# Projection phase: query, key and value bias handling, eviction split between engines, early key/value tiles and weight-load order

A Trainium2 kernel in raw Bass, reviewed for correctness before it was run.

## The reference

~~~python
import numpy as np
import jax
import jax.numpy as jnp
def _softmax(x, axis=-1):
    return jax.nn.softmax(x, axis=axis)
def _gelu(x):
    return jax.nn.gelu(x, approximate=True)
def _silu(x):
    return jax.nn.silu(x)
def _sigmoid(x):
    return jax.nn.sigmoid(x)
def _layernorm(x, axis=-1, eps=1e-05):
    m = jnp.mean(x, axis=axis, keepdims=True)
    v = jnp.var(x, axis=axis, keepdims=True)
    return (x - m) / jnp.sqrt(v + eps)
def _scatter_add(tgt, idx, src, axis=0):
    return tgt.at[idx].add(src)
def _segment_sum(src, seg, n):
    return jax.ops.segment_sum(src, seg, n)
kernel_name = 'mk_gnn_resnorm_d1_gnn_r8_258065'
def setup_inputs(seed: int=0):
    np.random.seed(seed)
    _w = jnp.asarray
    def _rec_inputs():
        import jax
        import jax.numpy as jnp
        _gk = jax.random.key(seed)
        x = -0.0003713 + 1 * jax.random.normal(jax.random.fold_in(_gk, 1), (6250, 256), jnp.float32)
        src = jax.random.randint(jax.random.fold_in(_gk, 2), (100000,), 0, 6250, jnp.int32)
        dst = jax.random.randint(jax.random.fold_in(_gk, 3), (100000,), 0, 6250, jnp.int32)
        _o = jnp.argsort(dst, stable=True)
        src = src[_o]
        dst = dst[_o]
        edge_type_5 = jax.random.randint(jax.random.fold_in(_gk, 12), (100000,), 0, 5, jnp.int32)
        return (x, src, dst, edge_type_5)
    x, src, dst, edge_type_5 = _rec_inputs()
    def _L0_gnn_setup():
        import jax, jax.numpy as jnp
        import numpy as np
        N = 6250
        E = 100000
        IN = 256
        HEADS = 4
        OUT = 64
        R = 5
        HD = HEADS * OUT
        key = jax.random.key(seed)
        ks = jax.random.split(key, 10)
        x = jax.random.normal(ks[0], (N, IN), jnp.float32)
        src = jax.random.randint(ks[1], (E,), 0, N, jnp.int32)
        dst = jax.random.randint(ks[2], (E,), 0, N, jnp.int32)
        edge_index = jnp.stack([src, dst])
        edge_type = jax.random.randint(ks[3], (E,), 0, R, jnp.int32)
        wlim = float(np.sqrt(6.0 / (IN + HD)))
        blim = float(1.0 / np.sqrt(IN))
        Wq = jax.random.uniform(ks[4], (R, IN, HD), jnp.float32, -wlim, wlim)
        Wk = jax.random.uniform(ks[5], (R, IN, HD), jnp.float32, -wlim, wlim)
        Wv = jax.random.uniform(ks[6], (R, IN, HD), jnp.float32, -wlim, wlim)
        bq = jax.random.uniform(ks[7], (R, HD), jnp.float32, -blim, blim)
        bk = jax.random.uniform(ks[8], (R, HD), jnp.float32, -blim, blim)
        bv = jax.random.uniform(ks[9], (R, HD), jnp.float32, -blim, blim)
        bias = jnp.zeros((HD,), jnp.float32)
        return {'x': x, 'edge_index': edge_index, 'edge_type': edge_type, 'Wq': Wq, 'bq': bq, 'Wk': Wk, 'bk': bk, 'Wv': Wv, 'bv': bv, 'bias': bias}
    _L0_gnn_all = _L0_gnn_setup()
    _L0_gnn_in = {k: v for k, v in _L0_gnn_all.items() if k in ('Wq', 'bq', 'Wk', 'bk', 'Wv', 'bv', 'bias')}
    del _L0_gnn_all
    return {'x': x, 'src': src, 'dst': dst, 'edge_type_5': edge_type_5, 'L0_gnn_Wq': _L0_gnn_in['Wq'], 'L0_gnn_bq': _L0_gnn_in['bq'], 'L0_gnn_Wk': _L0_gnn_in['Wk'], 'L0_gnn_bk': _L0_gnn_in['bk'], 'L0_gnn_Wv': _L0_gnn_in['Wv'], 'L0_gnn_bv': _L0_gnn_in['bv'], 'L0_gnn_bias': _L0_gnn_in['bias']}
def reference(x, src, dst, edge_type_5, L0_gnn_Wq, L0_gnn_bq, L0_gnn_Wk, L0_gnn_bk, L0_gnn_Wv, L0_gnn_bv, L0_gnn_bias):
    import jax
    import jax.numpy as jnp
    def _L0_gnn_ref(x, edge_index, edge_type, Wq, bq, Wk, bk, Wv, bv, bias):
        import jax, jax.numpy as jnp
        import numpy as np
        N = 6250
        E = 100000
        IN = 256
        HEADS = 4
        OUT = 64
        R = 5
        HD = HEADS * OUT
        scale = OUT ** (-0.5)
        Q = (jnp.einsum('nc,rch->rnh', x, Wq) + bq[:, None, :]).reshape(R, N, HEADS, OUT)
        K = (jnp.einsum('nc,rch->rnh', x, Wk) + bk[:, None, :]).reshape(R, N, HEADS, OUT)
        V = (jnp.einsum('nc,rch->rnh', x, Wv) + bv[:, None, :]).reshape(R, N, HEADS, OUT)
        src, dst = (edge_index[0], edge_index[1])
        q_i = Q[edge_type, dst]
        k_j = K[edge_type, src]
        v_j = V[edge_type, src]
        score = jnp.sum(q_i * k_j, axis=-1) * scale
        seg = dst * R + edge_type
        m = jax.ops.segment_max(score, seg, num_segments=N * R)
        e = jnp.exp(score - m[seg])
        s = jax.ops.segment_sum(e, seg, num_segments=N * R)
        alpha = e / s[seg]
        out = jax.ops.segment_sum(v_j * alpha[..., None], dst, num_segments=N)
        return out.reshape(N, HD) + bias
    edge_index = jnp.stack([src, dst])
    x = _layernorm(x + _L0_gnn_ref(x, edge_index, edge_type_5, L0_gnn_Wq, L0_gnn_bq, L0_gnn_Wk, L0_gnn_bk, L0_gnn_Wv, L0_gnn_bv, L0_gnn_bias), axis=-1)
    return x
_drawn_inputs = setup_inputs
def setup_inputs(seed=0):
    import zlib
    import numpy as np
    out = dict(_drawn_inputs(seed))
    spreads = {'L0_gnn_bias': (0.0, 0.1)}
    factors = {'L0_gnn_bq': 3.653, 'L0_gnn_bk': 8.0}
    for name, (base, spread) in spreads.items():
        noise = np.random.default_rng([zlib.crc32(name.encode()), seed]).standard_normal(out[name].shape)
        drawn = base * np.exp(spread * noise) if base else spread * noise
        out[name] = jnp.asarray(drawn.astype(out[name].dtype))
    for name, factor in factors.items():
        out[name] = (out[name] * factor).astype(out[name].dtype)
    return out
~~~

## The kernel before

This version passed the check below.

Parts that the change does not touch are left out, as marked.

~~~python
from contextlib import ExitStack
import concourse.bass as bass
from concourse import mybir
P = 128
def gnn_kernel(nc, x, src, dst, etype, Wq, bq, Wk, bk, Wv, bv, bias, out):
    f32, i32, u16, bf16 = mybir.dt.float32, mybir.dt.int32, mybir.dt.uint16, mybir.dt.bfloat16
    ALU, ACT, AX = mybir.AluOpType, mybir.ActivationFunctionType, mybir.AxisListType
    DVE, SPE, ACTE = mybir.EngineType.DVE, mybir.EngineType.SP, mybir.EngineType.Activation
    N, C = x.shape
    R = Wq.shape[0]
    H = 4
    D = C // H
    E = src.shape[0]
    KC = C // P
    NT = -(-N // P)
    LASTN = N - (NT - 1) * P
    SCALE = float(D) ** -0.5
    EPS = 1e-5
    BIG = 1.0e38
    UNITS = 3 * R
    QC = -(-R // 2)
    NOQ = NT * QC
    NO = NOQ + NT * R
    CH = 2 * C
    SRCS = 8192
    F = 1024
    FH = F // P
    T = 800
    FULL = E // T
    assert FULL * T == E and T + NT <= F and 96 < FULL <= P
    DUM = NT
    PAD = 1.9999998807907104
    HI = 8192
    DUMMY = R * SRCS
    G = 32
    NCK = -(-(E + P * NT) // (P * G))
    TT = NCK * G
    USED = -(-(E + P * NT) // P)
    SB = 4
    NSB = TT // SB
    PERC = G // SB
    AHEAD = 13
    LAG = AHEAD + 1
    ACT_TILES = SB - 1
    KL = 5
    KS = 23
    KSTEP = next(k for k in range(1, KS) if k * KL % KS == 1)
    QS = 3
    W = P + 3
    ACCW = P * NT
    N0MAX = P * NT
    assert TT - SB < USED <= TT
    RB = 32
    ROWS = -(-USED // FH)
    BLK = -(-(N * R + ROWS + ROWS * (RB - 1)) // (RB * P))
    NQ = BLK * RB
    EASE = 72
    assert F % RB == 0 and FH * P == F
    kv_tab = nc.dram_tensor("kv_tab", (R * N, 2 * C), f32).ap()
    q_tab = nc.dram_tensor("q_tab", (N * R, C), f32).ap()
    q_seg = nc.dram_tensor("q_seg", (NQ * P, C), f32).ap()
    seg_tab = nc.dram_tensor("seg_tab", (P * F // RB, RB), i32).ap()
    rel_tab = nc.dram_tensor("rel_tab", (P, F), bf16).ap()
    base_tab = nc.dram_tensor("base_tab", (P, FH), i32).ap()
# ... lines 65 to 68 left out
    NET = []
    TURNS = []
# ... lines 71 to 80 left out
    for k in range(11, 18):
# ... lines 82 to 85 left out
        for j in range(k - 11, -1, -1):
            add_layer("half", 1 << j)
        TURNS.append((len(NET), "toR", cur))
        cur = 1 - cur
        for j in range(9, -1, -1):
            add_layer("half", 1 << j)
    TURNS.append((len(NET), "last", cur))
    NET.append(("last", 0, 0, cur))
    NET.append(("last", 0, 1, cur))
    turn_at = {}
    pe_at, sort_at, ahead, seen = 9.0, 0.0, 0, 0
    OS = None
    for o in range(NO):
        pe_at += (3.7, 3.5, 1.9)[o % QC] if o < NOQ else 2.6
        if ahead < len(TURNS):
            entry, kind, _ = TURNS[ahead]
            if pe_at >= sort_at + entry - seen - 1.5:
                turn_at[o] = ahead
                turned = max(pe_at, sort_at + entry - seen) + 2
                pe_at = turned
                sort_at = turned
                seen = entry
                ahead += 1
        elif OS is None and pe_at >= sort_at + 100:
            OS = o
    OA = QC * (OS // QC + 1)
    OP = OS - 3
    assert OP not in turn_at and OP > max(turn_at)
    Z = NOQ - 3
    assert OS < OA < NOQ and Z + 15 + NCK + 4 < NO, Z
    ctx = ExitStack()
    with ctx:
        def sb(name, shape, dt=f32):
            return ctx.enter_context(nc.sbuf_tensor(name, shape, dt))
        def sem(name):
            return ctx.enter_context(nc.semaphore(name))
# ... lines 122 to 131 left out
        XF = sb("XF", [P, NCK, P + 1], bf16)
        PEN = sb("PEN", [P, P + 1], bf16)
# ... lines 134 to 139 left out
        REGION = 34394
        region = sb("region", [P, REGION])
        top = 0
        def cut(words):
            nonlocal top
            top += words
            assert top <= REGION, top
            return region[:, top - words:top]
        w_sb = cut(KC * UNITS * C).rearrange("p (k u c) -> p k u c", k=KC, c=C)
        b_sb = cut(2 * R * C)
        b3 = cut(R * C // 2)[0:3].bitcast(bf16)
        XS = 4
        x_sb = cut(XS * C).rearrange("p (s c) -> p s c", s=XS)
        stage_q = cut(2 * R * C).rearrange("p (s w) -> p s w", s=2)
        PQ = 13
        pq = cut(PQ * C).rearrange("p (s c) -> p s c", s=PQ)
        stage = cut(2 * 2 * R * C).rearrange("p (s w) -> p s w", s=2)
        bq_sb = stage[:, 1, 0:R * C]
        keys = [cut(F), cut(F)]
        lof, real, segi_w, is_head, is_tail = cut(TT), cut(TT), cut(TT), cut(TT), cut(TT)
        segi = segi_w.bitcast(i32)
        src_i, dst_i, typ_i = lof.bitcast(i32)[:, 0:T], real.bitcast(i32)[:, 0:T], segi[:, 0:T]
        signs = cut(7 * P).rearrange("p (k n) -> p k n", k=7)
        bits_i = cut(8 * P).bitcast(i32).rearrange("p (k n) -> p k n", k=8)
        part_i = cut(2).bitcast(i32)
        odd = cut(1)
        dum_i = cut(DUM).bitcast(i32)
        segp = cut(TT + 1)
        sel0, selL, shiftm, wrapm = cut(P), cut(P), cut(P), cut(P)
        iota_i = cut(W + 1).bitcast(i32)
        by_head = cut(2 * P).rearrange("p (s n) -> p s n", s=2)
        bias_in, bias_r = cut(C)[0:R], cut(C)[0:R]
        bias_hi, bias_mid, bias_lo = (cut(C // 2)[0:R].bitcast(bf16) for _ in range(3))
        ones3 = cut(P // 2)[0:3].bitcast(bf16)
        by_head_next = cut(2 * P)[0:1].rearrange("p (s n) -> p s n", s=2)
        seg_list, blk_i = cut(NQ).bitcast(i32), cut(BLK).bitcast(i32)
        cT = keys[1 - cur]
        other = keys[cur]
        nodef = other[:, 0:TT]
        XT = bits_i.rearrange("p k n -> p (k n)").bitcast(f32)[:, 0:TT + 1]
        n0f = signs.rearrange("p k n -> p (k n)")[0:1, 0:TT]
        pqf, st0, st1 = pq.rearrange("p s c -> p (s c)"), stage[:, 0, :], stage[:, 1, R * C:2 * R * C]
        rk, word, place = keys[cur], pqf[:, 0:F].bitcast(i32), pqf[:, F:2 * F].bitcast(i32)
        rel_b, base_i = pqf[:, 2 * F:2 * F + F // 2].bitcast(bf16), pqf[:, 5 * F // 2:5 * F // 2 + FH].bitcast(i32)
# ... lines 184 to 191 left out
        RING = SB * KS * C
# ... lines 193 to 197 left out
        CS = 2 * PERC
# ... lines 199 to 209 left out
        XQ = 8
# ... lines 211 to 231 left out
        sums = ctx.enter_context(nc.psum_tensor("sums", [P, 4, 512], f32))
        bank = [sums[:, i, :] for i in range(4)]
        pairs = ctx.enter_context(nc.psum_tensor("pairs", [P, 2, 512], f32))
        bank += [pairs[:, i, :] for i in range(2)]
        bank += [ctx.enter_context(nc.psum_tensor(f"bank{i}", [P, 512], f32)) for i in (6, 7)]
        qk = pairs.rearrange("p b (i w) -> p (b i) w", w=C)
        s_const = sem("s_const")
        s_pool = sem("s_pool")
        s_blank = sem("s_blank")
        s_edges = sem("s_edges")
        s_w = [sem(f"s_w{r}") for r in range(R)]
        s_wq = sem("s_wq")
        s_b, s_bq = sem("s_b"), sem("s_bq")
        s_bin, s_split, s_b3 = sem("s_bias_in"), sem("s_bias_split"), sem("s_bias_rows")
        s_bias = sem("s_bias")
        s_x = [sem(f"s_x{i}") for i in range(XS)]
        s_xT, s_xTc = sem("s_xT"), sem("s_xTc")
        s_proj, s_evA, s_evD = sem("s_proj"), sem("s_evicted_act"), sem("s_evicted_dve")
        s_ranks, s_nblk, s_prefix, s_blocks = sem("s_ranks"), sem("s_nblk"), sem("s_prefix"), sem("s_blocks")
        s_tabs, s_list, s_base = sem("s_tabs"), sem("s_list"), sem("s_base_row")
        s_pq = [sem(f"s_pq{i}") for i in range(PQ)]
        s_pqout = [sem(f"s_pqout{i}") for i in range(PQ)]
        s_kvout = [sem("s_kvout0"), sem("s_kvout1")]
        s_qout = [sem("s_qout0"), sem("s_qout1")]
        s_dve = sem("s_dve")
        s_sort, s_turn, s_back = sem("s_sort"), sem("s_turn"), sem("s_back")
# ... lines 258 to 278 left out
        class Chain:
            def __init__(self, eng, sem):
                self.eng, self.sem, self.n = eng, sem, 0
            def go(self, ins):
                self.n += 1
                ins.then_inc(self.sem, 1)
            def join(self):
                self.eng.wait_ge(self.sem, self.n)
            def __call__(self, ins):
                self.go(ins)
                self.join()
        def chunk(o):
            if o < NOQ:
                c0 = (o % QC) * CH
                return o // QC, 2 * R * C + c0, min(CH, R * C - c0)
            return (o - NOQ) // R, (o - NOQ) % R * CH, CH
        def wait_evicted(eng, o):
            if o < OA:
                eng.wait_ge(s_evA, o + 1)
            else:
                eng.wait_ge(s_evD, o - OA + 1)
        def gathered(s):
            return 16 * SB * (s // KL + 1) - (16 * (TT - USED) if s == NSB - 1 else 0)
        def spot(s):
            return KSTEP * s % KS
        def piece(s):
            c, k = (s + 1) // PERC - 1, (s + 1) % PERC
            return (c, k) if 0 <= c < NCK else (0, PERC)
        def done_chunks(j):
            done = (j - EASE) * (NO - NOQ) // NQ
            return NOQ - OA + done if done > 0 else 0
        def wait_pq_out(eng):
            for i in range(PQ):
                eng.wait_ge(s_pqout[i], 16 * len(range(i, NQ, PQ)))
        def nodes(t):
            return P if t < NT - 1 else LASTN
        def group(g):
            assert NT % 4 == 1
            k = min(4, NT - 4 * g)
            return (P if 4 * g + k < NT else LASTN), 4 * (g % 2), k
        def parts(t):
            return ((0, P),) if t < NT - 1 else ((0, LASTN // 16 * 16), (LASTN // 16 * 16, LASTN))
        block = ctx.enter_context(nc.Block())
        @block.gpsimd
        def _(pool):
            c = Chain(pool, s_pool)
# ... lines 325 to 328 left out
            diagonal(ident, 0, -1)
            c(nc.gpsimd.iota(part_i[:, 0:1], [[1, 1]], base=0, channel_multiplier=1))
            c(nc.gpsimd.iota(dum_i[:], [[1, DUM]], base=0, channel_multiplier=DUM))
            for a in range(7):
                c(nc.gpsimd.iota(bits_i[:, a, :], [[0, P >> (a + 1)], [-2, 2], [0, 1 << a]], base=1,
                                 channel_multiplier=0))
            c(nc.gpsimd.iota(bits_i[:, 7, :], [[0, P]], base=1, channel_multiplier=0))
            c(nc.gpsimd.iota(place[:], [[1, F]], base=1, channel_multiplier=0))
            c(nc.gpsimd.iota(iota_i[:, 0:W], [[1, W]], base=0, channel_multiplier=0))
            nc.gpsimd.iota(iota_i[:, W:W + 1], [[1, 1]], base=0, channel_multiplier=0).then_inc(s_const, 1)
            diagonal(sel0, 0, 0)
            diagonal(selL, 1 - P, 0)
            diagonal(shiftm, 1, -1)
            diagonal(wrapm, 1 - P, -P)
            c(nc.gpsimd.memset(ones3[:], 1.0))
            nc.gpsimd.memset(eps_t[:], EPS).then_inc(s_const, 1)
            pool.wait_ge(s_bin, 16)
            c(nc.gpsimd.tensor_copy(bias_hi[:], bias_in[:]))
            c(nc.gpsimd.tensor_tensor(bias_r[:], bias_in[:], bias_hi[:], ALU.subtract))
            c(nc.gpsimd.tensor_copy(bias_mid[:], bias_r[:]))
            c(nc.gpsimd.tensor_tensor(bias_r[:], bias_r[:], bias_mid[:], ALU.subtract))
            nc.gpsimd.tensor_copy(bias_lo[:], bias_r[:]).then_inc(s_split, 1)
            pool.wait_ge(s_ranks, 1)
            pool.dma_start(rel_tab[:, :], rel_b[:]).then_inc(s_tabs, 16)
            pool.wait_ge(s_blocks, 1)
            pool.dma_start(base_tab[:, :], base_i[:]).then_inc(s_tabs, 16)
            pool.dma_start(seg_tab.rearrange("(p b) i -> p (b i)", p=P), place[:]).then_inc(s_tabs, 16)
            pool.wait_ge(s_tabs, 48)
            pool.dma_start(base_row[:], base_tab.rearrange("p f -> (p f)")[0:TT].rearrange("(o t) -> o t", o=1)
                           ).then_inc(s_base, 16)
            for b in range(BLK):
                pool.indirect_dma_start(seg_list[:, b * RB:(b + 1) * RB], None, seg_tab,
                                        bass.IndirectOffsetOnAxis(ap=blk_i[:, b:b + 1], axis=0)).then_inc(s_list, 16)
            pool.wait_ge(s_list, 16 * BLK)
            pool.wait_ge(s_qout[0], 16 * (NT // 2 + 2))
            pool.wait_ge(s_qout[1], 16 * (NT // 2))
            for j in range(NQ):
                if done_chunks(j) > 0:
                    pool.wait_ge(s_evD, done_chunks(j))
                if j >= PQ:
                    pool.wait_ge(s_pqout[j % PQ], 16 * (j // PQ))
                pool.indirect_dma_start(pq[:, j % PQ, :], None, q_tab,
                                        bass.IndirectOffsetOnAxis(ap=seg_list[:, j:j + 1], axis=0)
                                        ).then_inc(s_pq[j % PQ], 16)
            pool.wait_ge(s_ready, 1)
            for s in range(NSB):
                if s >= KS - KL:
                    pool.wait_ge(s_agg, SB * (s - KS + KL + 1))
                if s >= KL:
                    pool.wait_ge(s_mul, 2 * (s - KL + 1))
                for i in range(SB):
                    t = s * SB + i
# ... lines 381 to 383 left out
                    pool.indirect_dma_start(ring_row[:, a:a + 2 * C], None, kv_tab,
                                            bass.IndirectOffsetOnAxis(ap=kvidx[:, t:t + 1], axis=0)
                                            ).then_inc(s_got[s % KL], 16)
            pool.wait_ge(s_bias, 16)
            for t in range(NT):
                n = nodes(t)
                pool.wait_ge(s_xf[t % XQ], 16 * (t // XQ + 1) + (16 if t == NT - 1 else 0))
                nc.gpsimd.tensor_tensor(xf[0:n, t % XQ, :], xf[0:n, t % XQ, :], bias_sb[0:n, :], ALU.add
                                        ).then_inc(s_xb, 1)
        @block.sync
        def _(sp):
            def load_x(t):
                n = nodes(t)
                sp.dma_start(x_sb[0:n, t % XS, :], x[t * P:t * P + n, :]).then_inc(s_x[t % XS], 16)
            load_x(0)
            sp.wait_ge(s_blank, 3)
            for a, v in ((src_i, src), (typ_i, etype), (dst_i, dst)):
                rows_in = v.rearrange("(p t) -> p t", t=T)
                for lo, hi in ((0, 112), (112, FULL)):
                    sp.dma_start(a[lo:hi, :], rows_in[lo:hi, :]).then_inc(s_edges, 16)
            for t in range(1, XS):
                load_x(t)
            sp.wait_ge(s_split, 1)
            for j, part in enumerate((bias_hi, bias_mid, bias_lo)):
                sp.dma_start(b3[j:j + 1, :].rearrange("o (u c) -> o u c", c=C), part[:]).then_inc(s_b3, 16)
            for u, b in ((0, bv), (1, bk)):
                for q in range(R):
                    sp.dma_start(b_sb[:, (2 * q + u) * C:(2 * q + u + 1) * C],
                                 b[q:q + 1, :].broadcast_to([P, C])).then_inc(s_b, 16)
            for q in range(R):
                sp.dma_start(bq_sb[:, q * C:(q + 1) * C], bq[q:q + 1, :].broadcast_to([P, C])).then_inc(s_bq, 16)
            def keep_queries(j):
                sp.wait_ge(s_pq[j % PQ], 16 * (j // PQ + 1))
                sp.dma_start(q_seg_rows[j // RB, j % RB], pq[:, j % PQ, :]).then_inc(s_pqout[j % PQ], 16)
            for t in range(NT):
                if t + XS < NT:
                    sp.wait_ge(s_xT, t + 1)
                    load_x(t + XS)
                wait_evicted(sp, QC * (t + 1) - 1)
                for lo, hi in parts(t):
                    sp.dma_start(q_rows[t * P + lo:t * P + hi, :, :],
                                 stage_q[lo:hi, t % 2, :].rearrange("p (r c) -> p r c", r=R)
                                 ).then_inc(s_qout[t % 2], 16)
            for j in range(NQ):
                keep_queries(j)
            sp.wait_ge(s_ready, 1)
            sp.wait_ge(s_base, 16)
            for s in range(NSB):
                if s >= QS:
                    sp.wait_ge(s_lift, 2 * (s - QS + 1))
                sp.dma_start(bcr[:, s % QS, :],
                             rel_rows[s * SB * P:(s + 1) * SB * P].rearrange("(o w) -> o w", o=1).broadcast_to([P, SB * P])
                             ).then_inc(s_rel[s % QS], 16)
                _, at = nc.values_load_multi_w_load_instructions(
                    base_row[0:1, s * SB:(s + 1) * SB], engines=[SPE], min_val=0, max_val=(NQ - 1) * P,
                    skip_runtime_bounds_check_because="the program limits them")
                for i in range(SB):
                    sp.dma_start(qring[:, s % QS, i, :], q_seg[bass.ds(at[i], P), :]).then_inc(s_gotq[s % QS], 16)
            sp.wait_ge(s_lift, 2 * NSB)
            sp.dma_start(bias_sb[:], bias.rearrange("(o c) -> o c", o=1).broadcast_to([P, C])).then_inc(s_bias, 16)
            def load_xf(t):
                for lo, hi in parts(t):
                    sp.dma_start(xf[lo:hi, t % XQ, :], x[t * P + lo:t * P + hi, :]).then_inc(s_xf[t % XQ], 16)
            for t in range(XQ):
                load_xf(t)
            for u in range(NT + 4):
                if u + XQ < NT:
                    sp.wait_ge(s_y, u + 1)
                    load_xf(u + XQ)
                t = u - 4
                if t >= 0:
                    sp.wait_ge(s_o, t + 1)
                    for lo, hi in parts(t):
                        sp.dma_start(out[t * P + lo:t * P + hi, :], of[lo:hi, t % 8, :]).then_inc(s_of[t % 8], 16)
            for i in range(8):
                sp.wait_ge(s_of[i], 16 * (len(range(i, NT, 8)) + (1 if (NT - 1) % 8 == i else 0)))
        @block.tensor
        def _(pe):
# ... lines 462 to 496 left out
            def shift_rows():
                pe.wait_ge(s_castc, 1)
                for b, lo, hi in ((5, 0, 512), (6, 512, TT)):
                    nc.tensor.matmul(bank[b][:, 0:hi - lo], shiftm[:], segp[:, lo + 1:hi + 1], start=True, stop=False)
                    done = nc.tensor.matmul(bank[b][:, 0:hi - lo], wrapm[:], segp[:, lo:hi], start=False, stop=True)
                done.then_inc(s_shift, 1)
            def turn_same(k):
                pe.wait_ge(s_rep, k + 1)
                if k >= 2:
                    pe.wait_ge(s_X, k - 1)
                b = bank[5 + k % 2]
                nc.tensor.transpose(b[:, 0:P], by_head[:, k % 2, :], ident[:])
                nc.tensor.transpose(b[:, P:P + 1], by_head_next[:, k % 2, :], ident[0:1, 0:1]).then_inc(s_XR, 1)
            pe.wait_ge(s_const, 2)
            turn_x(0)
            pe.wait_ge(s_b3, 48)
            for o in range(NO):
                t, c0, w = chunk(o)
                n = nodes(t)
                if o < QC:
                    pe.wait_ge(s_wq, 16 * R)
                if NOQ <= o < NOQ + R:
                    pe.wait_ge(s_w[o - NOQ], 32)
                if o < NOQ and o % QC == 0:
                    pe.wait_ge(s_xTc, t + 1)
                if o >= 4:
                    wait_evicted(pe, o - 4)
                if o < OA:
                    nc.tensor.matmul(bank[o % 4][0:n, 0:w], ones3[0:3, 0:n],
                                     b3[0:3, c0 - 2 * R * C:c0 - 2 * R * C + w], start=True, stop=False)
                for k in range(KC):
                    done = nc.tensor.matmul(bank[o % 4][0:n, 0:w], acc[:, k, t * P:t * P + n],
                                            w_sb[:, k, :, :].rearrange("p u c -> p (u c)")[:, c0:c0 + w],
                                            start=(k == 0 and o >= OA), stop=(k == KC - 1))
                done.then_inc(s_proj, 1)
                if o < NOQ and o % QC == 0 and t + 1 < NT:
                    turn_x(t + 1)
                if o in turn_at:
                    turn_keys(turn_at[o])
                if o == OP:
                    prefix()
                if o == Z + 5:
# ... lines 539 to 549 left out
            def turn_carries(c, m):
                pe.wait_ge(s_cr, 2 * c + m + 1)
                nc.tensor.transpose(bank[7][:, 0:1], cfw[:, 0:P], ident[0:1, 0:1])
                nc.tensor.transpose(bank[7][:, 1:2], cbw[:, 1:P + 1], ident[0:1, 0:1]).then_inc(s_carT, 1)
            def weights_a(s):
                c, k = piece(s)
# ... lines 556 to 559 left out
            def weights_b(s):
# ... lines 561 to 569 left out
                if k == 5:
                    pe.wait_ge(s_al, c + 1)
                    nc.tensor.transpose(bank[6][:, P:2 * P], al[:], ident[:]).then_inc(s_aT, 1)
            def aggregate(q):
                pe.wait_ge(s_oh, q + 1)
# ... lines 575 to 629 left out
            for t in range(NT):
                n = nodes(t)
                if t >= 4:
                    pe.wait_ge(s_y, t - 3)
                y = bank[t % 4]
                for half in range(2):
                    done = nc.tensor.matmul(y[0:n, half * P:(half + 1) * P], acc[:, half, t * P:t * P + n], ident[:],
                                            start=True, stop=True)
                done.then_inc(s_yp, 1)
        @block.scalar
        def _(act):
            act.dma_start(bias_in[:], bq[:, :]).then_inc(s_bin, 16)
            for r in range(R):
                act.dma_start(w_sb[:, :, 2 * R + r, :], Wq[r].rearrange("(k p) c -> p k c", k=KC)).then_inc(s_wq, 16)
            for r in range(R):
                act.dma_start(w_sb[:, :, 2 * r + 1, :], Wk[r].rearrange("(k p) c -> p k c", k=KC)).then_inc(s_w[r], 16)
                act.dma_start(w_sb[:, :, 2 * r, :], Wv[r].rearrange("(k p) c -> p k c", k=KC)).then_inc(s_w[r], 16)
            def copy_xT(t):
                n = nodes(t)
                act.wait_ge(s_xT, t + 1)
                nc.scalar.copy(acc[:, :, t * P:t * P + n],
                               bank[4][:, 0:C].rearrange("p (k n) -> p k n", k=KC)[:, :, 0:n]).then_inc(s_xTc, 1)
            def evict(o):
                t, c0, w = chunk(o)
                n = nodes(t)
                if o < NOQ and o % QC == 0 and t >= 2:
                    act.wait_ge(s_qout[t % 2], 16 * (t // 2))
                if o >= NOQ and (o - NOQ) % R == 0 and t >= 2:
                    act.wait_ge(s_kvout[t % 2], 16 * (t // 2))
                act.wait_ge(s_proj, o + 1)
                to = stage_q[0:n, t % 2, c0 - 2 * R * C:c0 - 2 * R * C + w] if o < NOQ else stage[0:n, t % 2, c0:c0 + w]
                nc.scalar.copy(to, bank[o % 4][0:n, 0:w]).then_inc(s_evA, 1)
            def store_kv(t):
                last = NOQ + R * (t + 1) - 1
                if last - R + 1 < OA:
                    wait_evicted(act, min(last, OA - 1))
                if last >= OA:
                    wait_evicted(act, last)
                for lo, hi in parts(t):
                    act.dma_start(kv_rows[t * P + lo:t * P + hi, :, :],
                                  stage[lo:hi, t % 2, :].rearrange("p (r c) -> p r c", r=R)).then_inc(s_kvout[t % 2], 16)
            def repeat_heads(k):
                act.wait_ge(s_XT, 1)
                if k >= 2:
                    act.wait_ge(s_XR, k - 1)
                nc.scalar.copy(by_head_next[:, k % 2, :].rearrange("p (h g) -> p h g", h=H),
                               XT[0:1, k * G + 1:(k + 1) * G + 1].unsqueeze(1).broadcast_to([1, H, G]))
                nc.scalar.copy(by_head[:, k % 2, :].rearrange("p (h g) -> p h g", h=H),
                               XT[:, k * G:(k + 1) * G].unsqueeze(1).broadcast_to([P, H, G])).then_inc(s_rep, 1)
            copy_xT(0)
            for o in range(NO):
                if o < OA:
                    evict(o)
                if o < NOQ and o % QC == 0 and o // QC + 1 < NT:
                    copy_xT(o // QC + 1)
                if o in turn_at and TURNS[turn_at[o]][1] == "toR":
                    m = turn_at[o]
                    act.wait_ge(s_turn, 2 * m + 1)
                    nc.scalar.copy(keys[1 - TURNS[m][2]][:, 512:1024], bank[6][:]).then_inc(s_back, 1)
                if Z + 13 <= o < Z + 13 + NCK:
                    k = o - Z - 13
                    act.wait_ge(s_XR, k + 1)
                    nc.scalar.copy(XF[:, k, :], bank[5 + k % 2][:, 0:P + 1]).then_inc(s_X, 1)
                if Z + 12 <= o < Z + 12 + NCK:
                    repeat_heads(o - Z - 12)
                if o > NOQ and (o - NOQ) % R == 0:
                    store_kv((o - NOQ) // R - 1)
            for r in range(R):
                wait_evicted(act, NO - R + r)
                for lo, hi in parts(NT - 1):
                    act.dma_start(kv_rows[(NT - 1) * P + lo:(NT - 1) * P + hi, r, :],
                                  stage[lo:hi, (NT - 1) % 2, r * CH:(r + 1) * CH]).then_inc(s_kvout[(NT - 1) % 2], 16)
            def move_rows(n):
                act.wait_ge(s_rowT, n)
# ... lines 704 to 807 left out
        def _(dve):
# ... lines 809 to 831 left out
            def sort_entry(e):
# ... lines 833 to 835 left out
                if kind in ("flip", "half"):
# ... lines 837 to 842 left out
                    if back:
                        dve.wait_ge(s_turn, 2 * back[0] + 2)
                        dve.wait_ge(s_back, len([m for m in TURNS[0:back[0] + 1] if m[1] == "toR"]))
                        one, other_half = bank[5][:].unsqueeze(1), a[:, :, 1, :]
                    nc.vector.tensor_tensor(to[:, :, half, :], one, other_half,
                                            ALU.max if half else ALU.min).then_inc(s_sort, 1)
                else:
                    m = [u for u in range(len(TURNS)) if TURNS[u][0] == e - half and TURNS[u][1] != "toR"][0]
# ... lines 851 to 859 left out
            def indices(step):
                two = cT.bitcast(u16).rearrange("p (f z) -> p f z", z=2)
                if step == 0:
                    dve.wait_ge(s_sort, len(NET))
                    c.go(nc.vector.tensor_scalar(real[:], two[:, 0:TT, 0], float(DUMMY), None, ALU.is_lt))
                    c(nc.vector.tensor_scalar(segi[:], cT.bitcast(i32)[:, 0:TT], 13, 0xFFFF,
# ... lines 866 to 880 left out
                if step == 4:
                    nc.vector.tensor_scalar(nodef[:], nodef[:], float(P * NT), None, ALU.min).then_inc(s_node, 1)
                    dve.wait_ge(s_node, 1)
                    c(nc.vector.tensor_scalar(n0i[:], nodef[0:1, :], float(N0MAX), None, ALU.min))
# ... lines 885 to 938 left out
            def ranks():
# ... lines 940 to 952 left out
                nc.vector.scalar_tensor_tensor(out=rel_b.rearrange("p (f n) -> p f n", n=P),
                                               in0=cum.rearrange("p (f n) -> p f n", n=P), scalar=1.0,
                                               in1=base_l.unsqueeze(2).broadcast_to([P, FH, P]), op0=ALU.subtract,
                                               op1=ALU.subtract).then_inc(s_ranks, 1)
                c(nc.vector.scalar_tensor_tensor(out=word[:], in0=seg_r[:], scalar=10, in1=place[:],
                                                 op0=ALU.logical_shift_left, op1=ALU.bitwise_or))
# ... lines 959 to 984 left out
                c(nc.vector.scalar_tensor_tensor(out=b32[:], in0=part_f[:, 0:1], scalar=float(per), in1=b32[:],
                                                 op0=ALU.mult, op1=ALU.add))
                c.go(nc.vector.tensor_scalar(bcnt[:], bval[:], float((ROWS + 1) * per), None, ALU.is_lt))
                c(nc.vector.tensor_scalar(bval[:], bval[:], float(per), b32[:, 0:1], ALU.subtract, ALU.subtract))
                c(nc.vector.tensor_tensor(bval[:], bval[:], bcnt[:], ALU.mult))
                nc.vector.tensor_scalar(blk_i[:], bval[:], b32[:, 0:1], None, ALU.add).then_inc(s_blocks, 1)
            for e in range(len(NET)):
                sort_entry(e)
            dve.wait_ge(s_sort, len(NET))
            ranks()
            for step in range(4):
                indices(step)
            dve.wait_ge(s_b, 16 * 2 * R)
            dve.wait_ge(s_bq, 16 * R)
            for o in range(OS, NO):
                t, c0, w = chunk(o)
                n = nodes(t)
                if OA <= o < NOQ:
                    if o % QC == 0:
                        dve.wait_ge(s_qout[t % 2], 16 * (t // 2))
                    dve.wait_ge(s_proj, o + 1)
                    q0 = c0 - 2 * R * C
                    nc.vector.tensor_tensor(stage_q[0:n, t % 2, q0:q0 + w], bank[o % 4][0:n, 0:w],
                                            bq_sb[0:n, q0:q0 + w], ALU.add).then_inc(s_evD, 1)
                if o >= NOQ:
                    if t >= 2 and c0 == 0:
                        dve.wait_ge(s_kvout[t % 2], 16 * (t // 2))
                    dve.wait_ge(s_proj, o + 1)
                    nc.vector.tensor_tensor(stage[0:n, t % 2, c0:c0 + w], bank[o % 4][0:n, 0:w],
                                            b_sb[0:n, c0:c0 + w], ALU.add).then_inc(s_evD, 1)
                if o >= Z + 4:
                    indices(o - Z)
            dve.wait_ge(s_proj, NO)
            dve.wait_ge(s_evA, OA)
            dve.wait_ge(s_evD, NO - OA)
            dve.wait_ge(s_kvout[0], 16 * (NT // 2 + 2 * R))
            dve.wait_ge(s_kvout[1], 16 * (NT // 2))
            dve.wait_ge(s_qout[0], 16 * (NT // 2 + 2))
            dve.wait_ge(s_qout[1], 16 * (NT // 2))
            wait_pq_out(dve)
            c(nc.vector.memset(edge_rows[:], 0.0))
            nc.vector.memset(car[:], 0.0).then_inc(s_ready, 1)
            def turned_one_hot(s):
                dve.wait_ge(s_rel[s % QS], 16 * (s // QS + 1))
                if s >= 2:
                    dve.wait_ge(s_lift, 2 * (s - 1))
                nc.vector.tensor_scalar(oht[:, s % 2, :], bcr[:, s % QS, :], part_f[:, 0:1], None, ALU.is_equal
                                        ).then_inc(s_oht, 1)
            def products(s, half):
# ... lines 1034 to 1041 left out
            def scores(s):
                dve.wait_ge(s_mul, 2 * s + 2)
                g = SB * (s % PERC)
                nc.vector.tensor_reduce(sc[:, (s // PERC) % 2, :, g:g + SB].rearrange("p h g -> p g h"),
                                        prod.rearrange("p i (h d) -> p i h d", h=H), AX.X, ALU.add).then_inc(s_sc, 1)
            def scans(to, data, flags, op, start):
                c.go(nc.vector.tensor_tensor_scan(to[:, 0, :], flags[:, 0:P], data[:], start[0], op[0], op[1]))
                return nc.vector.tensor_tensor_scan(to[:, 1, ::-1], flags[:, P:0:-1], data[:, ::-1], start[1],
# ... lines 1050 to 1056 left out
            def weights_a(s):
# ... lines 1058 to 1062 left out
                if age == 2:
                    dve.wait_ge(s_car, 2 * k + 1)
                    c(scans(full, S_sb, PEN, peak, (car[:, 0:1], car[:, 1:2])))
                    c(nc.vector.tensor_tensor(M_sb[:], full[:, 0, :], full[:, 1, :], ALU.max))
                    nc.vector.tensor_tensor(d_sb[:], S_sb[:], M_sb[:], ALU.subtract).then_inc(s_d, 1)
                if age == 3:
                    dve.wait_ge(s_exp, k + 1)
                    scans(ends, x_ex, XF[:, k, :], total, (0.0, 0.0)).then_inc(s_ends, 1)
                if age == 4:
                    dve.wait_ge(s_car, 2 * k + 2)
                    c(scans(full, x_ex, XF[:, k, :], total, (car[:, 0:1], car[:, 1:2])))
                    c(nc.vector.tensor_tensor(D_sb[:], full[:, 0, :], full[:, 1, :], ALU.add))
                    nc.vector.tensor_tensor(D_sb[:], D_sb[:], x_ex[:], ALU.subtract).then_inc(s_D, 1)
                if age == 5:
                    dve.wait_ge(s_D, k + 1)
# ... lines 1078 to 1092 left out
            def payload(q):
# ... lines 1094 to 1096 left out
                v = ring_v[:, i, spot(q), :].rearrange("p (h d) -> p h d", h=H)
                nc.vector.tensor_tensor(v, v, alT[:, :, g:g + 1].broadcast_to([P, H, D]), ALU.mult).then_inc(s_pay_dve, 1)
            def sum_records(k):
                nc.vector.tensor_reduce(recT[:, :, :, k], cols[:, k % 2 * PERC:(k % 2 + 1) * PERC].rearrange(
# ... lines 1101 to 1163 left out
            c(nc.vector.tensor_reduce(mg4[0:64, :], mk[0:64], AX.X, ALU.max))
            nc.vector.tensor_tensor(d4[0:64, :], M4[0:64, :], mg4[0:64, :], ALU.subtract).then_inc(s_r4, 1)
            dve.wait_ge(s_r5, 1)
            nc.vector.tensor_tensor(dw4[0:64, :], w4[0:64, :], D4[0:64, :], ALU.mult).then_inc(s_r6, 1)
# ... lines 1168 to 1172 left out
            nc.vector.tensor_tensor(recV[0:64, :].rearrange("p (h d) -> p h d", h=H),
                                    bank[5][0:64, 0:C].rearrange("p (h d) -> p h d", h=H),
                                    wn4[0:64, :].unsqueeze(2).broadcast_to([64, H, D]), ALU.mult).then_inc(s_r9, 1)
            dve.wait_ge(s_r10, 1)
            rv = bank[6][:, 0:P].rearrange("p (h s c) -> p h s c", h=2, s=2)
# ... lines 1178 to 1225 left out
_INS = ["x", "src", "dst", "edge_type_5", "L0_gnn_Wq", "L0_gnn_bq", "L0_gnn_Wk", "L0_gnn_bk", "L0_gnn_Wv",
        "L0_gnn_bv", "L0_gnn_bias"]
def kernel(**inputs):
# ... lines 1229 to 1233 left out
    args = [nc.dram_tensor(n, a.shape, mybir.dt.from_np(a.dtype), kind="ExternalInput").ap()
            for n, a in arrays.items()]
    out = nc.dram_tensor("out_0", inputs["x"].shape, mybir.dt.float32, kind="ExternalOutput").ap()
# ... lines 1237 to 1239 left out
~~~

## The change

The bias rows for Q no longer go through the TensorE as three bf16 parts. ScalarE evicts the raw projection and GpSimd adds the exact fp32 bias in place in SBUF before SP stores it. ScalarE also evicts the first four key/value tiles, through six slots cut from `stage` and `stage_q`, so the VectorE can finish sorting and ranking before it takes over at chunk `OA`. The Wk, Wv and K/V bias loads move behind the first query tiles, so that they do not delay the start.

~~~diff
--- before.py
+++ after.py
@@ -93,11 +93,11 @@
     NET.append(("last", 0, 0, cur))
     NET.append(("last", 0, 1, cur))
     turn_at = {}
     pe_at, sort_at, ahead, seen = 9.0, 0.0, 0, 0
-    OS = None
+    OP = None
     for o in range(NO):
-        pe_at += (3.7, 3.5, 1.9)[o % QC] if o < NOQ else 2.6
+        pe_at += (3.1, 2.9, 1.5)[o % QC] if o < NOQ else 2.6
         if ahead < len(TURNS):
             entry, kind, _ = TURNS[ahead]
             if pe_at >= sort_at + entry - seen - 1.5:
                 turn_at[o] = ahead
@@ -105,15 +105,16 @@
                 pe_at = turned
                 sort_at = turned
                 seen = entry
                 ahead += 1
-        elif OS is None and pe_at >= sort_at + 100:
-            OS = o
-    OA = QC * (OS // QC + 1)
-    OP = OS - 3
-    assert OP not in turn_at and OP > max(turn_at)
-    Z = NOQ - 3
-    assert OS < OA < NOQ and Z + 15 + NCK + 4 < NO, Z
+        elif OP is None and pe_at >= sort_at + 30:
+            OP = o
+    assert OP is not None and max(turn_at) < OP < NOQ
+    EARLY = 4
+    SLOTS = 6
+    OA = NOQ + R * EARLY
+    Z = OA - 3
+    assert EARLY % 2 == 0 and Z + 15 + NCK + 4 < NO, Z
     ctx = ExitStack()
     with ctx:
         def sb(name, shape, dt=f32):
             return ctx.enter_context(nc.sbuf_tensor(name, shape, dt))
@@ -146,16 +147,17 @@
             assert top <= REGION, top
             return region[:, top - words:top]
         w_sb = cut(KC * UNITS * C).rearrange("p (k u c) -> p k u c", k=KC, c=C)
         b_sb = cut(2 * R * C)
-        b3 = cut(R * C // 2)[0:3].bitcast(bf16)
+        bq_sb = cut(R * C)
         XS = 4
         x_sb = cut(XS * C).rearrange("p (s c) -> p s c", s=XS)
         stage_q = cut(2 * R * C).rearrange("p (s w) -> p s w", s=2)
         PQ = 13
         pq = cut(PQ * C).rearrange("p (s c) -> p s c", s=PQ)
         stage = cut(2 * 2 * R * C).rearrange("p (s w) -> p s w", s=2)
-        bq_sb = stage[:, 1, 0:R * C]
+        early = [stage[:, 1, 0:CH], stage[:, 1, CH:2 * CH]]
+        early += [stage_q[:, u, v * CH:(v + 1) * CH] for u in (1, 0) for v in range(2)]
         keys = [cut(F), cut(F)]
         lof, real, segi_w, is_head, is_tail = cut(TT), cut(TT), cut(TT), cut(TT), cut(TT)
         segi = segi_w.bitcast(i32)
         src_i, dst_i, typ_i = lof.bitcast(i32)[:, 0:T], real.bitcast(i32)[:, 0:T], segi[:, 0:T]
@@ -167,11 +169,8 @@
         segp = cut(TT + 1)
         sel0, selL, shiftm, wrapm = cut(P), cut(P), cut(P), cut(P)
         iota_i = cut(W + 1).bitcast(i32)
         by_head = cut(2 * P).rearrange("p (s n) -> p s n", s=2)
-        bias_in, bias_r = cut(C)[0:R], cut(C)[0:R]
-        bias_hi, bias_mid, bias_lo = (cut(C // 2)[0:R].bitcast(bf16) for _ in range(3))
-        ones3 = cut(P // 2)[0:3].bitcast(bf16)
         by_head_next = cut(2 * P)[0:1].rearrange("p (s n) -> p s n", s=2)
         seg_list, blk_i = cut(NQ).bitcast(i32), cut(BLK).bitcast(i32)
         cT = keys[1 - cur]
         other = keys[cur]
@@ -241,9 +240,10 @@
         s_edges = sem("s_edges")
         s_w = [sem(f"s_w{r}") for r in range(R)]
         s_wq = sem("s_wq")
         s_b, s_bq = sem("s_b"), sem("s_bq")
-        s_bin, s_split, s_b3 = sem("s_bias_in"), sem("s_bias_split"), sem("s_bias_rows")
+        s_biased = sem("s_biased")
+        s_early = [sem(f"s_early{i}") for i in range(SLOTS)]
         s_bias = sem("s_bias")
         s_x = [sem(f"s_x{i}") for i in range(XS)]
         s_xT, s_xTc = sem("s_xT"), sem("s_xTc")
         s_proj, s_evA, s_evD = sem("s_proj"), sem("s_evicted_act"), sem("s_evicted_dve")
@@ -306,8 +306,13 @@
             return (c, k) if 0 <= c < NCK else (0, PERC)
         def done_chunks(j):
             done = (j - EASE) * (NO - NOQ) // NQ
             return NOQ - OA + done if done > 0 else 0
+        def early_slot(o):
+            return (o - NOQ) % SLOTS
+        def wait_early_out(eng, slots):
+            for i in slots:
+                eng.wait_ge(s_early[i], 16 * len(range(i, OA - NOQ, SLOTS)))
         def wait_pq_out(eng):
             for i in range(PQ):
                 eng.wait_ge(s_pqout[i], 16 * len(range(i, NQ, PQ)))
         def nodes(t):
@@ -339,16 +344,22 @@
             diagonal(sel0, 0, 0)
             diagonal(selL, 1 - P, 0)
             diagonal(shiftm, 1, -1)
             diagonal(wrapm, 1 - P, -P)
-            c(nc.gpsimd.memset(ones3[:], 1.0))
             nc.gpsimd.memset(eps_t[:], EPS).then_inc(s_const, 1)
-            pool.wait_ge(s_bin, 16)
-            c(nc.gpsimd.tensor_copy(bias_hi[:], bias_in[:]))
-            c(nc.gpsimd.tensor_tensor(bias_r[:], bias_in[:], bias_hi[:], ALU.subtract))
-            c(nc.gpsimd.tensor_copy(bias_mid[:], bias_r[:]))
-            c(nc.gpsimd.tensor_tensor(bias_r[:], bias_r[:], bias_mid[:], ALU.subtract))
-            nc.gpsimd.tensor_copy(bias_lo[:], bias_r[:]).then_inc(s_split, 1)
+            pool.wait_ge(s_bq, 16 * R)
+            for o in range(OA):
+                t, c0, w = chunk(o)
+                n = nodes(t)
+                if o == NOQ:
+                    pool.wait_ge(s_b, 16 * 2 * R)
+                pool.wait_ge(s_evA, o + 1)
+                if o < NOQ:
+                    q0 = c0 - 2 * R * C
+                    to, add = stage_q[0:n, t % 2, q0:q0 + w], bq_sb[0:n, q0:q0 + w]
+                else:
+                    to, add = early[early_slot(o)], b_sb[:, c0:c0 + w]
+                nc.gpsimd.tensor_tensor(to, to, add, ALU.add).then_inc(s_biased, 1)
             pool.wait_ge(s_ranks, 1)
             pool.dma_start(rel_tab[:, :], rel_b[:]).then_inc(s_tabs, 16)
             pool.wait_ge(s_blocks, 1)
             pool.dma_start(base_tab[:, :], base_i[:]).then_inc(s_tabs, 16)
@@ -402,15 +413,8 @@
                 for lo, hi in ((0, 112), (112, FULL)):
                     sp.dma_start(a[lo:hi, :], rows_in[lo:hi, :]).then_inc(s_edges, 16)
             for t in range(1, XS):
                 load_x(t)
-            sp.wait_ge(s_split, 1)
-            for j, part in enumerate((bias_hi, bias_mid, bias_lo)):
-                sp.dma_start(b3[j:j + 1, :].rearrange("o (u c) -> o u c", c=C), part[:]).then_inc(s_b3, 16)
-            for u, b in ((0, bv), (1, bk)):
-                for q in range(R):
-                    sp.dma_start(b_sb[:, (2 * q + u) * C:(2 * q + u + 1) * C],
-                                 b[q:q + 1, :].broadcast_to([P, C])).then_inc(s_b, 16)
             for q in range(R):
                 sp.dma_start(bq_sb[:, q * C:(q + 1) * C], bq[q:q + 1, :].broadcast_to([P, C])).then_inc(s_bq, 16)
             def keep_queries(j):
                 sp.wait_ge(s_pq[j % PQ], 16 * (j // PQ + 1))
@@ -418,13 +422,23 @@
             for t in range(NT):
                 if t + XS < NT:
                     sp.wait_ge(s_xT, t + 1)
                     load_x(t + XS)
-                wait_evicted(sp, QC * (t + 1) - 1)
+                if t == 1:
+                    for u, b in ((0, bv), (1, bk)):
+                        for q in range(R):
+                            sp.dma_start(b_sb[:, (2 * q + u) * C:(2 * q + u + 1) * C],
+                                         b[q:q + 1, :].broadcast_to([P, C])).then_inc(s_b, 16)
+                sp.wait_ge(s_biased, QC * (t + 1))
                 for lo, hi in parts(t):
                     sp.dma_start(q_rows[t * P + lo:t * P + hi, :, :],
                                  stage_q[lo:hi, t % 2, :].rearrange("p (r c) -> p r c", r=R)
                                  ).then_inc(s_qout[t % 2], 16)
+            for o in range(NOQ, OA):
+                t, r = (o - NOQ) // R, (o - NOQ) % R
+                sp.wait_ge(s_biased, o + 1)
+                sp.dma_start(kv_rows[t * P:(t + 1) * P, r, :], early[early_slot(o)]
+                             ).then_inc(s_early[early_slot(o)], 16)
             for j in range(NQ):
                 keep_queries(j)
             sp.wait_ge(s_ready, 1)
             sp.wait_ge(s_base, 16)
@@ -508,9 +522,8 @@
                 nc.tensor.transpose(b[:, 0:P], by_head[:, k % 2, :], ident[:])
                 nc.tensor.transpose(b[:, P:P + 1], by_head_next[:, k % 2, :], ident[0:1, 0:1]).then_inc(s_XR, 1)
             pe.wait_ge(s_const, 2)
             turn_x(0)
-            pe.wait_ge(s_b3, 48)
             for o in range(NO):
                 t, c0, w = chunk(o)
                 n = nodes(t)
                 if o < QC:
@@ -520,15 +533,12 @@
                 if o < NOQ and o % QC == 0:
                     pe.wait_ge(s_xTc, t + 1)
                 if o >= 4:
                     wait_evicted(pe, o - 4)
-                if o < OA:
-                    nc.tensor.matmul(bank[o % 4][0:n, 0:w], ones3[0:3, 0:n],
-                                     b3[0:3, c0 - 2 * R * C:c0 - 2 * R * C + w], start=True, stop=False)
                 for k in range(KC):
                     done = nc.tensor.matmul(bank[o % 4][0:n, 0:w], acc[:, k, t * P:t * P + n],
                                             w_sb[:, k, :, :].rearrange("p u c -> p (u c)")[:, c0:c0 + w],
-                                            start=(k == 0 and o >= OA), stop=(k == KC - 1))
+                                            start=(k == 0), stop=(k == KC - 1))
                 done.then_inc(s_proj, 1)
                 if o < NOQ and o % QC == 0 and t + 1 < NT:
                     turn_x(t + 1)
                 if o in turn_at:
@@ -637,14 +647,10 @@
                                             start=True, stop=True)
                 done.then_inc(s_yp, 1)
         @block.scalar
         def _(act):
-            act.dma_start(bias_in[:], bq[:, :]).then_inc(s_bin, 16)
             for r in range(R):
                 act.dma_start(w_sb[:, :, 2 * R + r, :], Wq[r].rearrange("(k p) c -> p k c", k=KC)).then_inc(s_wq, 16)
-            for r in range(R):
-                act.dma_start(w_sb[:, :, 2 * r + 1, :], Wk[r].rearrange("(k p) c -> p k c", k=KC)).then_inc(s_w[r], 16)
-                act.dma_start(w_sb[:, :, 2 * r, :], Wv[r].rearrange("(k p) c -> p k c", k=KC)).then_inc(s_w[r], 16)
             def copy_xT(t):
                 n = nodes(t)
                 act.wait_ge(s_xT, t + 1)
                 nc.scalar.copy(acc[:, :, t * P:t * P + n],
@@ -653,19 +659,25 @@
                 t, c0, w = chunk(o)
                 n = nodes(t)
                 if o < NOQ and o % QC == 0 and t >= 2:
                     act.wait_ge(s_qout[t % 2], 16 * (t // 2))
-                if o >= NOQ and (o - NOQ) % R == 0 and t >= 2:
-                    act.wait_ge(s_kvout[t % 2], 16 * (t // 2))
+                if o >= NOQ:
+                    k = early_slot(o)
+                    if k in (2, 3) and o < NOQ + SLOTS:
+                        act.wait_ge(s_qout[1], 16 * (NT // 2))
+                    if k in (4, 5) and o < NOQ + SLOTS:
+                        act.wait_ge(s_qout[0], 16 * (NT // 2 + 2))
+                    if o >= NOQ + SLOTS:
+                        act.wait_ge(s_early[k], 16 * ((o - NOQ) // SLOTS))
                 act.wait_ge(s_proj, o + 1)
-                to = stage_q[0:n, t % 2, c0 - 2 * R * C:c0 - 2 * R * C + w] if o < NOQ else stage[0:n, t % 2, c0:c0 + w]
+                if o < NOQ:
+                    q0 = c0 - 2 * R * C
+                    to = stage_q[0:n, t % 2, q0:q0 + w]
+                else:
+                    to = early[early_slot(o)]
                 nc.scalar.copy(to, bank[o % 4][0:n, 0:w]).then_inc(s_evA, 1)
             def store_kv(t):
-                last = NOQ + R * (t + 1) - 1
-                if last - R + 1 < OA:
-                    wait_evicted(act, min(last, OA - 1))
-                if last >= OA:
-                    wait_evicted(act, last)
+                wait_evicted(act, NOQ + R * (t + 1) - 1)
                 for lo, hi in parts(t):
                     act.dma_start(kv_rows[t * P + lo:t * P + hi, :, :],
                                   stage[lo:hi, t % 2, :].rearrange("p (r c) -> p r c", r=R)).then_inc(s_kvout[t % 2], 16)
             def repeat_heads(k):
@@ -691,9 +703,13 @@
                     act.wait_ge(s_XR, k + 1)
                     nc.scalar.copy(XF[:, k, :], bank[5 + k % 2][:, 0:P + 1]).then_inc(s_X, 1)
                 if Z + 12 <= o < Z + 12 + NCK:
                     repeat_heads(o - Z - 12)
-                if o > NOQ and (o - NOQ) % R == 0:
+                if o < QC * (2 + R) and o % QC == QC - 1 and o >= QC * 2:
+                    r = o // QC - 2
+                    act.dma_start(w_sb[:, :, 2 * r + 1, :], Wk[r].rearrange("(k p) c -> p k c", k=KC)).then_inc(s_w[r], 16)
+                    act.dma_start(w_sb[:, :, 2 * r, :], Wv[r].rearrange("(k p) c -> p k c", k=KC)).then_inc(s_w[r], 16)
+                if o > OA and (o - NOQ) % R == 0:
                     store_kv((o - NOQ) // R - 1)
             for r in range(R):
                 wait_evicted(act, NO - R + r)
                 for lo, hi in parts(NT - 1):
@@ -994,32 +1010,26 @@
             ranks()
             for step in range(4):
                 indices(step)
             dve.wait_ge(s_b, 16 * 2 * R)
-            dve.wait_ge(s_bq, 16 * R)
-            for o in range(OS, NO):
+            for o in range(OA, NO):
                 t, c0, w = chunk(o)
                 n = nodes(t)
-                if OA <= o < NOQ:
-                    if o % QC == 0:
-                        dve.wait_ge(s_qout[t % 2], 16 * (t // 2))
-                    dve.wait_ge(s_proj, o + 1)
-                    q0 = c0 - 2 * R * C
-                    nc.vector.tensor_tensor(stage_q[0:n, t % 2, q0:q0 + w], bank[o % 4][0:n, 0:w],
-                                            bq_sb[0:n, q0:q0 + w], ALU.add).then_inc(s_evD, 1)
-                if o >= NOQ:
-                    if t >= 2 and c0 == 0:
-                        dve.wait_ge(s_kvout[t % 2], 16 * (t // 2))
-                    dve.wait_ge(s_proj, o + 1)
-                    nc.vector.tensor_tensor(stage[0:n, t % 2, c0:c0 + w], bank[o % 4][0:n, 0:w],
-                                            b_sb[0:n, c0:c0 + w], ALU.add).then_inc(s_evD, 1)
+                if c0 == 0 and t >= EARLY + 2:
+                    dve.wait_ge(s_kvout[t % 2], 16 * ((t - EARLY) // 2))
+                if c0 == 0 and t == EARLY + 1:
+                    wait_early_out(dve, (0, 1))
+                dve.wait_ge(s_proj, o + 1)
+                nc.vector.tensor_tensor(stage[0:n, t % 2, c0:c0 + w], bank[o % 4][0:n, 0:w],
+                                        b_sb[0:n, c0:c0 + w], ALU.add).then_inc(s_evD, 1)
                 if o >= Z + 4:
                     indices(o - Z)
             dve.wait_ge(s_proj, NO)
             dve.wait_ge(s_evA, OA)
             dve.wait_ge(s_evD, NO - OA)
-            dve.wait_ge(s_kvout[0], 16 * (NT // 2 + 2 * R))
-            dve.wait_ge(s_kvout[1], 16 * (NT // 2))
+            wait_early_out(dve, range(SLOTS))
+            dve.wait_ge(s_kvout[0], 16 * ((NT - EARLY) // 2 + 2 * R))
+            dve.wait_ge(s_kvout[1], 16 * ((NT - EARLY) // 2))
             dve.wait_ge(s_qout[0], 16 * (NT // 2 + 2))
             dve.wait_ge(s_qout[1], 16 * (NT // 2))
             wait_pq_out(dve)
             c(nc.vector.memset(edge_rows[:], 0.0))
~~~

## The check

The check is the build for the chip, then a run in the instruction-level simulator with its race detector on. The run must end, and the outputs must be finite and agree with the reference within bounds. The ways it can end:

A. it passes
B. a data race: two accesses to the same memory (SBUF, PSUM or DRAM) that nothing orders, a PSUM bank conflict among them
C. a semaphore race: a wait that different increments can meet, or an increment or clear that is not ordered with a wait and can change what the wait sees
D. deadlock or hang: instructions wait on each other for ever, whether the build finds the cycle, the simulator stops, or the run times out
E. NaN or inf turns up in an output or on the way
F. wrong values: finite, but they differ from the reference by more than the check allows
G. a read of memory that was never written or still holds another tile's data, or an access out of bounds
H. the build refuses the kernel: no space, an operand or instruction that the hardware rules do not allow, or a check of the builder such as low-precision accumulation
I. the chip stops the program with an error

## The review, before the run

Numbers used: NT = 49, QC = 3, NOQ = 147, NO = 392, OA = 167, Z = 164, NQ = 288.

**Build-time schedule.** Walking the turn simulation with the new costs (15 turns, entries 110 to 320) puts the last turn at o = 122. `OP` falls at about 134 or 135, so `max(turn_at) < OP < NOQ` holds. Z + 15 + 26 + 4 = 209 < 392. The cuts total about 34,018 words against `REGION = 34394`; removing `b3`, the bias splits and `ones3` more than pays for `bq_sb`.

**stage_q.** ScalarE writes it, GpSimd adds after `pool.wait_ge(s_evA, o + 1)`, and SP stores after `sp.wait_ge(s_biased, QC * (t + 1))`. ScalarE reuses it after `s_qout[t % 2] >= 16 * (t // 2)`. Every pair is ordered. Totals are 26 DMAs on `s_qout[0]` (25 tiles, the last in two parts) and 24 on `s_qout[1]`, matching the waits.

**Early slots.**
- Twenty chunks over six slots give 4, 4, 3, 3, 3, 3 stores, which is what `len(range(i, OA - NOQ, SLOTS))` yields.
- Slots 2 and 3 lie in `stage_q[:, 1]` and wait for all of `s_qout[1]`. Slots 4 and 5 lie in `stage_q[:, 0]` and wait for all of `s_qout[0]`.
- Reuse waits `16 * ((o - NOQ) // SLOTS)`, so each slot semaphore has one DMA in flight.
- Slots 0 and 1 occupy `stage[:, 1, 0:1024]`, clear of `st1`, which starts at 1280. VectorE first touches them at t = 5, after `wait_early_out(dve, (0, 1))`.

**Key/value stores.** `o > OA` makes the first `store_kv` tile 4, at o = 172. Even tiles 4 to 46 are 22 DMAs plus 10 for tile 48, and odd tiles are 22. The end waits and `(t - EARLY) // 2` agree. Early stores cover tiles 0 to 3 only, all of 128 rows. `s_ready` waits for every early store before `kv_tab` is gathered.

**PSUM banks 0 to 3.** PE waits for `wait_evicted(pe, o - 4)`. ScalarE makes 167 increments and VectorE 225, matching `OA` and `NO - OA`. `start=(k == 0)` now opens every group, so removing the ones matmul leaves no stale accumulation.

**Weights and biases.** Wk/Wv loads trigger at o = 8, 11, 14, 17, 20, giving r = 0 to 4; PE waits for 32 on each. `s_b` and `s_bq` are waited for at full totals. SP issues `bq_sb` before anything that needs GpSimd's add.

**Deadlock.** GpSimd now does 167 adds before its `s_ranks` wait. Those need ScalarE and PE only through chunk 166. Through chunk 166 PE needs no VectorE eviction, only the sort turns and the prefix, which VectorE reaches without its eviction loop. `done_chunks` may be negative, but the caller tests for > 0; its maximum is 162 of 225.

**Shifted index steps.** Z moves by 20, a multiple of R, of 4 banks and of two tile parities. VectorE's steps, ScalarE's head copies and `store_kv` therefore keep their relative order.

**Least trusted place.** VectorE used to evict the last Q chunks, so `s_qout` also placed GpSimd's gathers into `pq` after `indices(0..3)`. That edge is gone. The visible aliases in `pq` (`word`, `place`, `rel_b`, `base_i`) are ordered by `s_ranks`, `s_blocks` and `s_tabs`. The shown index steps use `keys`, `real`, `segi` and `nodef`, which lie elsewhere. Similarly, PE can reach Z + 5 before VectorE starts evicting, but `cast_rows`, which it runs there, has its own `s_node` wait. Some of that code is not shown, so a small race risk remains.

**Numerics.** An fp32 add replaces a three-way bf16 split; shapes and the V, K column order match `b_sb`. GpSimd touches only SBUF, as the Trainium skill's "PSUM — Partial Sum Buffer" requires. No early slot is read before a full 128-row write.

Chances: A 86%, B 5%, C 2%, D 3%, E 0.5%, F 1%, G 1%, H 1%, I 0.5%.

Forecast: A

## The result

The version passed the check. It also gave the right result on a Trainium2 chip.

## Why

The version passed the check and was right on a chip. The counts use NT = 49, QC = 3, NOQ = 147, R = 5, `EARLY = 4`, `SLOTS = 6`, so `OA` = 167 and NO = 392. None of the slips below was run.

**In-place bias add.** ScalarE writes the raw projection, and GpSimd starts only after `pool.wait_ge(s_evA, o + 1)`. SP stores a Q tile only after `sp.wait_ge(s_biased, QC * (t + 1))`. ScalarE comes back to that half after `s_qout[t % 2] >= 16 * (t // 2)`. Had SP kept waiting on the eviction, the store would have been unordered with the add.

**PSUM groups.** The ones matmul used to open each group for chunks below the old `OA`. With it gone, `start=(k == 0)` opens every group. Leaving `k == 0 and o >= OA` would have left the first 167 chunks without a start flag, to add to old sums wherever the written bits were set. Bank reuse waits for chunk o - 4. That is ScalarE's `s_evA` through o = 170, then VectorE's `s_evD` from o = 171.

**Slots taken from `stage_q`.** Slots 2 and 3 lie in half 1, and slots 4 and 5 in half 0. Their first use waits for every Q store from that half: 24 DMAs on `s_qout[1]`, and 26 on `s_qout[0]` because the last tile goes in two parts. A count of `NT // 2 + 1` on half 0 would let ScalarE overwrite it before the last store had fully completed.

**Slots taken from `stage`.** Slots 0 and 1 are last filled at o = 165 and 166. VectorE first writes these slots at tile 5, from o = 172, after `wait_early_out(dve, (0, 1))`. VectorE's `s_proj` wait reaches back to ScalarE's evictions, but not to GpSimd's last add or SP's last store in each slot. Without the new wait those accesses would be unordered. `EARLY` must be even, so that VectorE's first tile, 4, lands in half 0; the assert states it.

**Stores against gathers.** The 20 early stores split 4, 4, 3, 3, 3, 3 over the slot semaphores. The later tiles give 22 + 10 and 22 on `s_kvout`, matching `16 * ((NT - EARLY) // 2 + 2 * R)` and its odd twin. VectorE waits for all of them before `s_ready`, which the `kv_tab` gathers wait for. SP issues the `q_seg` stores after the early ones, but the Trainium skill's "DMA: Bandwidth & Descriptors" says that order of issue does not order completion.

**No wait cycle.** GpSimd makes its 167 adds and then reaches `pool.wait_ge(s_ranks, 1)`. The adds need chunks 0 to 166 from PE and ScalarE. PE needs no VectorE eviction for these; as far as the code is printed, it depends on VectorE through the sort turns and `prefix()`. VectorE reaches the code that feeds those before its eviction loop at `OA`. SP issues the bias loads GpSimd needs before any `s_biased` wait that depends on them.

**Negative pacing count.** `NOQ - OA` is now -20, so `done_chunks` can return as little as -19. The unchanged test `if done_chunks(j) > 0:` skips those waits. The largest value is 162 of 225 increments.

**Space.** The printed cuts sum to 34,018 words of 34,394. Keeping the 640 words of `b3` beside `bq_sb` would have tripped the assert in `cut`.

**Not settled.** The bodies of `prefix()`, most of `indices` and several aliases are left out. That the lost ordering between `indices(0..3)` and the gathers into `pq` does no harm rests on the clean run, not on a printed line. No timing is shown, so whether the change is faster is unknown.

## On a chip

A simulator pass is not a run on silicon, where the Trainium skill's "DMA: Bandwidth & Descriptors" says only the full semaphore count means that all data has landed. Here a Trainium2 run also gave the right result. Nothing shown tells how many runs were made or whether other timings were met.

## The review in hindsight

The forecast of A was right. What decided it was counting each reused buffer to the end: four and three stores per early slot, 26 and 24 Q stores, 22 + 10 and 22 later key/value stores, and 167 against 225 evictions.

The step "VectorE first touches them at t = 5, after `wait_early_out(dve, (0, 1))`" closed the most delicate reuse, since no other printed wait before that write links VectorE to the last of those stores.

The review also saw that `done_chunks` can now go negative and that the caller tests for it, and its space total of 34,018 words agrees with a recount. It named an ordering edge that the change removes, between `indices(0..3)` and the gathers into `pq`, and left it open with 5% on B. That was fair, because the lines that would close it are left out.

## What to carry to other kernels

When work moves from one engine to another, list the orderings the old engine gave for free, such as a store that could only follow its earlier steps, and find a new wait for each one that still matters. When a buffer is lent to a second use, count the stores of the first use, split tail tiles included, and check that the borrower waits for that full total. When an opening matmul is removed, check that the next one in the group now carries the start flag. For a read of what a DMA wrote, order of issue is no substitute for a wait on that DMA's full completion count.
